# A change to a kernel

A Trainium2 kernel in raw Bass. Each change is traced through the code before it is run; then its result is given, and at the end why.

## The inputs

From the reference program:

~~~python
kernel_name = 'mk_macaron_d1_jaxref_r4_24a286'
~~~

The reference program's inputs, by name, type and shape:

~~~text
L0_attn_x: float32 [2, 2048, 256]
L0_attn_Wq: float32 [256, 256]
L0_attn_bq: float32 [256]
L0_attn_Wk: float32 [256, 256]
L0_attn_bk: float32 [256]
L0_attn_Wv: float32 [256, 256]
L0_attn_bv: float32 [256]
L0_attn_Wo: float32 [256, 256]
L0_attn_bo: float32 [256]
L0_ffn_gate_w: float32 [16, 256]
L0_ffn_Wg: float32 [16, 512, 256]
L0_ffn_Wu: float32 [16, 512, 256]
L0_ffn_Wd: float32 [16, 256, 512]
L0_ffn_Ws_g: float32 [512, 256]
L0_ffn_Ws_u: float32 [512, 256]
L0_ffn_Ws_d: float32 [256, 512]
~~~

## The kernel

This version passes the check below. Parts that the changes do not touch are left out, as marked.

~~~python
from contextlib import ExitStack
import numpy as np
B, S, D = 2, 2048, 256
N = B * S
P = 128
NT = N // P
TPB = S // P
NQ = NT // 4
E, F = 16, 512
CAP = S * 2 // E
H, HD = 16, 16
VW = HD + 1
DC = D // P
FC = F // P
ROW = D + E
WQ = 16
EPS = 1e-5
SAFE_NORMS = 14000.0
XQ_AT = 100 * 1024
EARLY = 2
# ... lines 21 to 27 stand in the diff
NBITS = 30
ROWS_RING = 4
def by_quad_of(a):
    return a.rearrange("(q t p) d -> q p t d", t=4, p=P)
def nc_at(nc):
# ... lines 33 to 35 left out
        self.sem, self.by, self.base, self.total = sem, by, 0, 0
# ... lines 37 to 39 left out
    def done(self, ins):
        self.part(ins, self.by)
# ... lines 42 to 44 left out
    def at(self, n):
        return self.sem, self.base + int(n * self.by)
    def wait(self, eng, n):
        if n > 0:
            eng.wait_ge(*self.at(n))
# ... lines 50 to 52 left out
        self.at = {n: k for k, n in enumerate(names)}
# ... lines 54 to 58 left out
    def wait(self, eng, name, i, d=0):
        v = self.value(name, i, d)
        if isinstance(v, int) and v <= 0:
            return
        eng.wait_ge(self.sem, v)
    def done(self, ins, name):
        assert self.names[self.next] == name, (self.names[self.next], name)
        self.next = (self.next + 1) % self.K
        ins.then_inc(self.sem, 1)
# ... lines 68 to 87 left out
        self.mode, self.S, self.V, self.P, self.free = None, 0, 0, 0, 0
        self.exps, self.scored, self.valued, self.masked = [], [], [], []
        self.ended, self.begin = {}, None
        self.before, self.step = None, None
# ... lines 92 to 96 left out
        o.mode, o.S, o.V, o.P, o.free = self.mode, self.S, self.V, self.P, self.free
        o.exps, o.scored, o.valued, o.masked = list(self.exps), list(self.scored), list(self.valued), list(self.masked)
        o.ended = dict(self.ended)
        o.before, o.step = self, step
# ... lines 101 to 107 left out
        self.ring, self.source, self.share, self.mask_of, self.masks, self.frees = ring, source, share, mask_of, masks, frees
# ... lines 109 to 124 left out
        u, at = o.S, o.pe
# ... lines 126 to 142 left out
        at = max(o.pe, o.exps[self.source[i]] + self.FREED)
# ... lines 144 to 170 left out
        n.pe, n.mode, n.P, n.free = max(o.pe + self.DRAIN, o.bank[j % 2]) + self.PIECE, "P", k + 1, w
# ... lines 172 to 223 left out
class Program:
# ... lines 225 to 235 left out
        self.table = dram("token_table", [N, ROW])
        self.qk = [dram(n, [B * H * 2 * HD, S]) for n in ("q_rows", "k_rows")]
        self.shift = dram("shift", [B * H, 2, S])
    def counter(self, name, by=1):
# ... lines 240 to 243 left out
        at = self.nc.sbuf_base + -self.nc.sbuf_base % 32
# ... lines 245 to 269 left out
    def load_constants(self, st):
        nc, ALU = self.nc, self.ALU
        self.ident = st.sb("ident", [P, P])
# ... lines 273 to 299 left out
        with self.scope() as t, nc.Block() as blk:
            raw, gate = t.sb("raw", [P, 2 * P]), t.sb("gate_raw", [P, DC, E])
            s_in, s_id, s_gate, s_cast = self.own.sem("in"), self.own.sem("ident_in"), self.own.sem("gate_in"), self.own.sem("cast")
            @blk.sync
            def _(sp):
# ... lines 305 to 307 left out
                sp.dma_start(self.ident[:, :], self.ins["c_ident"]).then_inc(s_id, 16)
                sp.dma_start(raw[:, :], self.ins["c_masks"]).then_inc(s_in, 16)
# ... lines 310 to 316 left out
            def _(dve):
# ... lines 318 to 321 left out
                for k, m in enumerate((self.tri, self.ones)):
                    dve.tensor_copy(m[:, :], raw[:, k * P:(k + 1) * P])
# ... lines 324 to 330 left out
                for tt in range(TPB):
                    dve.tensor_scalar(self.token_of[:, tt, :], self.place.to_broadcast([P, E]), float(tt * P), None, ALU.add)
# ... lines 333 to 336 left out
    def ffn(self, x, out, first=0, ready=0, lead=False):
        nc, ALU, ACT, AX, bass = self.nc, self.ALU, self.ACT, self.AX, self.bass
        f32, f32r, bf16 = self.f32, self.f32r, self.bf16
        J, NI, W = NQ, NQ + E, 4 * P
        KN = 6
        with self.scope() as t, nc.Block() as blk:
# ... lines 343 to 347 left out
            raw = [t.sb("raw_g", [P, DC, F]), t.sb("raw_u", [P, DC, F])]
            columns_at = [region(f"columns{h}", 32 * KB) for h in range(2)]
            raw.append(t.sb("raw_d", [P, FC, D]))
# ... lines 351 to 353 left out
            XT = [columns_at[h]("XT", [P, J, DC, W], f32r) for h in range(2)]
            wts = [weights_at[k]("wts", [P, 6, DC * F], f32r) for k in range(2)]
            xn_all = weights_at[0]("xn", [P, KN, 4, D], f32)
            hT = [hidden_at(f"hT{h}", [P, 2, FC, W], f32r, 16 * KB * h) for h in range(2)]
            xq_all = hidden_at("xq", [P, J, 4, D], f32)
            gl, hf = t.sb("gl", [P, 2, W]), t.sb("hf", [P, 2, W])
            eo = t.sb("eo", [P, 2, 4, D])
# ... lines 361 to 366 left out
            std, rstd, shift = (t.sb(n_, [P, 2, 4]) for n_ in ("std", "rstd", "shift"))
# ... lines 368 to 371 left out
            pD = t.ps("pD", [P, 2, 2, D])
# ... lines 373 to 375 left out
                           for k, o in ((0, 0), (0, NT * E), (1, 0)))
            lgT = spare[:, 1, NT * E:NT * E + W]
            pL = lambda b: pD[:, b, :, :].rearrange("p r d -> p (r d)")
            by_tile = lambda b: (pX, pC)[b][:, :].rearrange("p (t h e) -> p t e h", h=2, e=E)
            pT = lambda q, c: pGU[:, 2 * (q % 2) + c, :]
# ... lines 381 to 387 stand in the diff
            def xn(q):
# ... lines 389 to 394 stand in the diff
            column = lambda s: s if s < J else s % 2
            sig = self.counter
            s_x = [sig(f"x{q}", 16) for q in range(J)]
            s_raw = [sig(f"raw{w}", 16) for w in range(3)]
            s_stored = [sig(f"stored{k}", 16) for k in range(KN)]
# ... lines 400 to 404 left out
            s_lg, s_lgT = sig("pe_lg"), sig("act_lgT")
            s_LT, s_L, s_turned, s_T, s_G, s_U, s_D, s_tot, s_rpe = (sig("pe_" + n_) for n_ in
                ("LT", "L", "rows", "T", "G", "U", "D", "tot", "route"))
            s_std, s_xn, s_xh, s_ex, s_gelu, s_hh, s_wh = (sig("act_" + n_) for n_ in
                ("std", "xn", "xh", "ex", "gelu", "hh", "wh"))
            s_st6, s_mv, s_rstd, s_shift, s_xl, s_soft, s_rowed, s_mul, s_hl, s_ev, s_wl, s_wt, s_dif, s_cnt, s_v, s_go, s_hot, s_idx = (
                sig("dve_" + n_) for n_ in ("stats", "mv", "rstd", "shift", "xl", "soft", "rows", "mul", "hl", "ev", "wl", "wt",
                                            "dif", "cnt", "route", "go", "hot", "idx"))
            s_wls = sig("pool_wl")
            s_Dq, s_evq = sig("pe_last_D"), sig("dve_last_ev")
            own_bank = lambda q: (pD[:, 0, 0, :], pX[:, 0:D], pD[:, 1, 0, :], pC[:, 0:D])[q]
            hooks = [(1, h) for h in "cfg"] + [(s, h) for s in range(2, J + 1) for h in "abcdefg"]
            search = {at: n for n, at in enumerate(hooks[:NBITS])}
            TE = TPB * E
            G = P // WQ
            NG = E // G
            FAR, ROUND = 4096.0, float(3 << 22)
# ... lines 422 to 447 left out
            def grouped(v, mask):
                with nc.allow_low_precision(reason="counts up to four"):
                    link(v, v.tensor_reduce(in_group[:, :, :, :].rearrange("p b g e -> p (b g) e"),
                                            mask[:, :, :, :].rearrange("p b (g r) e -> p (b g) e r", r=TG), AX.X, ALU.add))
            def thresholds(v):
                s_go.done(v.tensor_scalar(diag[:, :], self.pick, best[:, :].bitcast(f32), None, ALU.mult))
# ... lines 454 to 463 left out
            def needed(v):
                v.wait_ge(*s_rpe.at(2))
                s_go.done(v.tensor_scalar(need[:, :, :], by_expert, -1.0, float(CAP), ALU.mult, ALU.add))
            def select(v):
# ... lines 468 to 472 left out
                link(v, v.tensor_tensor(flat(fits), flat(fits), flat(eq), ALU.mult))
                link(v, v.tensor_tensor(flat(sel), flat(fits), flat(gt), ALU.add))
                grouped(v, sel)
                s_go.bump(v)
            def slots(v):
                v.wait_ge(*s_rpe.at(4))
                link(v, v.scalar_tensor_tensor(rank, flat(sel), -FAR, pC[:, :], ALU.mult, ALU.add))
                link(v, v.tensor_scalar(rank, rank, FAR - 1.0, None, ALU.add))
                link(v, v.tensor_scalar(quot, rank, 1.0 / WQ, 0.5 / WQ - 0.5, ALU.mult, ALU.add))
            def digits(v):
                link(v, v.tensor_scalar(quot, quot, ROUND, None, ALU.add))
# ... lines 484 to 501 left out
            def columns_of(v, b):
# ... lines 503 to 505 left out
                cols = own[:, b, :, :, :].rearrange("p n w g -> p (n w) g")
# ... lines 507 to 509 left out
            def rows_of(v):
                v.wait_ge(*s_rpe.at(7))
                link(v, v.tensor_tensor(mine, pC[:, :].rearrange("p (c w g) -> p c w g", w=8, g=G),
                                        self.own_column.unsqueeze(1).unsqueeze(3).to_broadcast([P, B * NG * 2, 8, G]), ALU.mult))
                link(v, v.tensor_reduce(found[:, :, :, :, :].rearrange("p b n h g -> p (b n h) g"),
                                        mine.rearrange("p c w g -> p c g w"), AX.X, ALU.add))
                for b in range(B):
                    m = v.tensor_scalar(idx[:, :, b, :].rearrange("p (n g) h -> p n h g", g=G), found[:, b, :, :, :],
                                        float(b * S), None, ALU.add)
                s_idx.done(m)
# ... lines 520 to 562 left out
            tv, xv, ov = quads(self.table[:, 0:D]), quads(x), quads(out)
            shared_src = [self.ins[n_].rearrange("(c p) f -> p c f", p=P) for n_ in ("WsgT", "WsuT", "WsdT")]
            expert_src = [self.ins[n_].rearrange("e (c p) f -> e p c f", p=P) for n_ in ("WgT", "WuT", "WdT")]
            def split_hi(a, k, w):
                s_wh.done(a.activation(weight(k, w, 0), raw[w][:, :, :], ACT.Copy))
            def split_lo(eng, k, w, by):
                by.done(eng.tensor_tensor(weight(k, w, 1), raw[w][:, :, :], weight(k, w, 0).bitcast(f32), ALU.subtract))
            @blk.sync
            def _(sp):
                def load_x(q):
                    s_x[q].done(sp.dma_start(xq(q), xv[q]))
                def load_weight(e, w):
                    s_wl.wait(sp, 3 * (e - 1) + w + 1)
                    s_raw[w].done(sp.dma_start(raw[w][:, :, :], expert_src[w][e]))
# ... lines 577 to 579 left out
                for q in range(J):
                    if q >= first and not ready:
                        load_x(q)
                for w in range(3):
                    s_raw[w].done(sp.dma_start(raw[w][:, :, :], shared_src[w]))
                if ready:
                    for k in range(4):
                        self.s_out[k].wait(sp, 2)
# ... lines 588 to 590 left out
                for w in range(3):
                    s_wls.wait(sp, w + 1)
                    s_raw[w].done(sp.dma_start(raw[w][:, :, :], expert_src[w][0]))
                with nc.allow_non_contiguous_dma(reason="64-byte rows"):
                    for b in range(B):
                        for j in range(4):
                            s_scores.part(sp.dma_start(self.table[:, D:ROW].rearrange("(b j t p) e -> b j p t e", b=B, t=4, p=P)[b][j],
# ... lines 598 to 618 left out
            def _(t_):
                def turn_x(q):
                    if q >= ready:
                        t_.wait_ge(*s_xn.at(q - ready + 1))
                    elif q < AHEAD:
                        t_.wait_ge(*self.s_ahead.at(q + 1))
                    else:
                        t_.wait_ge(*self.s_norm.at(q + 1))
                    s_xh.wait(t_, 2 * (q - 1))
# ... lines 628 to 634 stand in the diff
                    b, r = q // 4, q % 4
                    for c in range(DC):
                        for h in range(2):
                            m = t_.matmul(pL(b), self.gate[:, c, (3 - r) * 2 * E:(3 - r) * 2 * E + P], XT[h][:, q, c, :],
                                          start=(r, c, h) == (0, 0, 0), stop=(r, c, h) == (3, DC - 1, 1))
                    s_L.done(m)
                def turn_logits(b):
                    t_.wait_ge(*s_lgT.at(b + 1))
                    for j in range(4):
                        m = t_.transpose((pX, pC)[b][:, j * P:(j + 1) * P], lgT[:, j * P:(j + 1) * P], self.ident[:, :])
# ... lines 645 to 653 left out
                def gu(s, f, hook={}):
                    i = s - 1
                    n, k, col = 4 * i + f, slot(i), column(i)
                    if f == 0:
                        s_xl.wait(t_, 2 * max(i + 1, J))
                        if i < J:
                            t_.wait_ge(*s_wls.at(2))
                        else:
                            s_wl.wait(t_, 3 * (i - J) + 2)
                    for w, (ps, user, by) in enumerate(((pG, s_gelu, s_G), (pU, s_mul, s_U))):
                        user.wait(t_, n - 1)
                        for c in range(DC):
                            cols = slice(f * P, (f + 1) * P)
                            m = self.product3(t_, ps(f % 2), weight(k, w, 0)[:, c, cols], weight(k, w, 1)[:, c, cols],
                                              XT[0][:, col, c, :], XT[1][:, col, c, :], c == 0, c == DC - 1)
                            if c == DC - 1:
# ... lines 670 to 672 left out
                def rows_down(d, q, c, to):
                    k = slot(d)
                    rows_ = slice(q * P, (q + 1) * P)
                    return self.product3(t_, to, hT[0][:, d % 2, c, rows_], hT[1][:, d % 2, c, rows_],
                                         weight(k, 2, 0)[:, c, :], weight(k, 2, 1)[:, c, :], c == 0, c == FC - 1)
                def down(s, h, hook={}):
                    d = s - 2
                    if h == 0:
                        t_.wait_ge(*s_hl.at(4 * (d + 1)))
                        if d < J:
                            t_.wait_ge(*s_wls.at(3))
# ... lines 684 to 707 left out
                def turn(item, c):
                    if c == 0:
                        s_rows[item % 2].wait(t_, (item - J) // 2 + 1)
                    if item > J:
                        s_xl.wait(t_, 2 * (item - 1) + c + 1)
# ... lines 713 to 762 left out
            def _(a):
                def deviation(q):
                    n = q - ready
                    a.wait_ge(*s_mv.at(n + 1))
                    s_rstd.wait(a, n - 1)
                    s_std.done(a.activation(std[:, n % 2, :], mv[:, n % 2, :, 1], ACT.Sqrt, bias=self.eps[:, :]))
                def normalize(q):
                    n = q - ready
                    a.wait_ge(*s_shift.at(n + 1))
                    if ready:
                        s_LT.wait(a, ring(q) + 1 if ring(q) < AHEAD else 0)
                    elif q >= KN:
                        s_stored[q % KN].wait(a, 1)
                        s_LT.wait(a, q - KN + 1)
                    for j in range(4):
                        m = a.activation(xn(q)[:, j, :], xq(q)[:, j, :], ACT.Identity, bias=shift[:, n % 2, j:j + 1],
                                         scale=rstd[:, n % 2, j:j + 1])
                    s_xn.done(m)
                def columns(q):
                    a.wait_ge(*s_LT.at(q + 1))
                    for c in range(DC):
                        s_xh.done(a.activation(XT[0][:, q, c, :], pT(q, c), ACT.Copy))
                def gathered(item):
                    s_U.wait(a, 4 * (item - 1))
                    for c in range(DC):
                        s_T.wait(a, 2 * (item - J) + c + 1)
                        s_xh.done(a.activation(XT[0][:, column(item), c, :], turned(c), ACT.Copy))
# ... lines 790 to 793 left out
                def exps(b):
                    a.wait_ge(*s_dif.at(b + 1))
                    tiles = slice(b * TPB, (b + 1) * TPB)
# ... lines 797 to 807 left out
                def split(item, w):
                    s_raw[w].wait(a, item - J + 2)
                    if item == J:
                        a.wait_ge(*s_LT.at(J))
                        for k in range(KN):
                            s_stored[k].wait(a, kept[k])
                    elif w < 2:
                        s_U.wait(a, 4 * (item - 1))
                    else:
# ... lines 817 to 832 stand in the diff
                else:
                    deviation(0)
                    for q in range(J + 1):
                        if q < J:
                            normalize(q)
                        if q + 1 < J:
                            deviation(q + 1)
                        if q >= 1:
                            columns(q - 1)
# ... lines 842 to 849 left out
                a.wait_ge(*s_xn.at(J - ready))
# ... lines 851 to 865 left out
                if lead:
# ... lines 867 to 869 left out
                    s_wh.done(a.activation(self.lead_w[0][:, :, :], self.qkv_raw[:, :, :], ACT.Copy))
# ... lines 871 to 873 left out
            def _(v):
                def statistics(q):
                    n = q - ready
                    if not ready:
                        v.wait_ge(*s_x[q].at(1))
                    s_mv.wait(v, n - 1)
                    for j in range(4):
                        m = v.bn_stats(st6[:, n % 2, j, :], xq(q)[:, j, :])
                    s_st6.done(m)
                    v.wait_ge(*s_st6.at(n + 1))
                    s_std.wait(v, n - 1)
                    s_shift.wait(v, n - 1)
                    self.settle(v)
                    for j in range(4):
                        m = v.bn_aggr(mv[:, n % 2, j, :], st6[:, n % 2, j, :])
                    s_mv.done(m)
                def scale(q):
                    n = q - ready
                    v.wait_ge(*s_std.at(n + 1))
                    s_xn.wait(v, n - 1)
                    s_rstd.done(v.reciprocal(rstd[:, n % 2, :], std[:, n % 2, :]))
                    v.wait_ge(*s_rstd.at(n + 1))
                    s_shift.done(v.scalar_tensor_tensor(shift[:, n % 2, :], mv[:, n % 2, :, 0], -1.0, rstd[:, n % 2, :],
                                                        ALU.mult, ALU.mult))
                def low_columns(q):
                    for c in range(DC):
                        v.wait_ge(*s_xh.at(2 * q + c + 1))
                        s_xl.done(v.tensor_tensor(XT[1][:, q, c, :], pT(q, c), XT[0][:, q, c, :].bitcast(f32), ALU.subtract))
# ... lines 902 to 908 left out
                def softmax_out(b):
# ... lines 910 to 915 left out
                    s_soft.done(v.tensor_tensor(scores[:, :, b, :, :], ex[:, ts, :].rearrange("p (t j) e -> p j t e", j=4), total, ALU.mult))
                def decide(n):
                    v.wait_ge(*s_tot.at(n + 1))
                    link(v, v.scalar_tensor_tensor(drop[:, :], pC[:, 0:1], float(CAP), self.powers[:, n:n + 1], ALU.is_lt, ALU.mult))
# ... lines 920 to 923 left out
                def side(s, h):
                    n = search.get((s, h))
                    if n is not None:
# ... lines 927 to 930 left out
                        with nc.allow_low_precision(reason="counts up to 512"):
                            s_cnt.done(v.tensor_scalar(ge[:, :], rows[:, :, :].rearrange("p j k -> p (j k)"), cand[:, :].bitcast(f32),
                                                       None, ALU.is_ge, ALU.add, accum_out=cnt[:, :]))
# ... lines 934 to 939 left out
                def mul(s, f):
# ... lines 941 to 945 left out
                    s_mul.done(v.tensor_tensor(hf[:, f % 2, :], gl[:, f % 2, :], pU(f % 2), ALU.mult))
# ... lines 947 to 950 left out
                def gathered(item):
                    for c in range(DC):
                        v.wait_ge(*s_xh.at(2 * item + c + 1))
                        s_xl.done(v.tensor_tensor(XT[1][:, column(item), c, :], turned(c),
                                                  XT[0][:, column(item), c, :].bitcast(f32), ALU.subtract))
                def evacuate(s, h):
# ... lines 957 to 966 left out
                    for r in range(2):
                        q = 2 * h + r
                        if d < J:
                            m = v.scalar_tensor_tensor(eo[:, k, q, :], pD[:, h, r, :], 0.5, eo[:, k, q, :], ALU.mult, ALU.add)
                        else:
                            m = v.tensor_scalar(eo[:, k, q, :], pD[:, h, r, :], wt[:, k, q:q + 1], 0.5, ALU.mult, ALU.mult)
                    s_ev.done(m)
                def evacuate_last(d):
# ... lines 975 to 977 left out
                    for q in range(4):
                        v.wait_ge(*s_Dq.at(q + 1))
                        s_evq.done(v.tensor_scalar(eo[:, k, q, :], own_bank(q), wt[:, k, q:q + 1], 0.5,
                                                   ALU.mult, ALU.mult))
                def gate_weights(item):
                    s_ev.wait(v, 2 * (item - 1))
                    col = xr[:, item % 2, :, :].rearrange("p q w -> p w q")[:, D + item - J:D + item - J + 1, :]
                    s_wt.done(v.tensor_copy(wt[:, item % 2, :].unsqueeze(1), col))
                def split(item, w):
# ... lines 987 to 1006 stand in the diff
                            statistics(q)
                        if q >= 3:
                            low_columns(q - 3)
                        if q < J:
                            scale(q)
# ... lines 1012 to 1080 left out
                if lead:
                    self.counter("proj_w", 16).wait(v, 2)
                    s_wh.wait(v, 3 * (E + 1) + 1)
# ... lines 1084 to 1099 left out
                    s_shift.done(v.scalar_tensor_tensor(self.lead[:, 1, :], mv[:, J % 2, :, 0], -1.0, self.lead[:, 0, :],
                                                        ALU.mult, ALU.mult))
                    s_shift.wait(v, J + 1)
            @blk.gpsimd
            def _(g):
                def gather(item):
                    k, e = item % 2, item - J
# ... lines 1107 to 1111 left out
                    for q in range(4):
                        s_rows[k].part(g.indirect_dma_start(xr[:, k, q, :], None, self.table[:, :],
                                                            bass.IndirectOffsetOnAxis(rows_[:, q:q + 1], 0)), 16)
                def scatter(item):
                    k, e = item % 2, item - J
# ... lines 1117 to 1122 left out
                    for q in range(4):
                        if item == NI - 1:
                            g.wait_ge(*s_evq.at(q + 1))
                            self.settle(g)
                        elif q % 2 == 0:
                            g.wait_ge(*s_ev.at(2 * item + q // 2 + 1))
                            self.settle(g)
                        sent = g.indirect_dma_start(out, bass.IndirectOffsetOnAxis(rows_[:, q:q + 1], 0), eo[:, k, q, :],
                                                    None, compute_op=ALU.add)
                        if item == NI - 1 and q < 2:
                            s_so[q].done(sent)
                        else:
                            s_sc[k].part(sent, 16)
                def split_shared(w):
                    if ready:
                        s_raw[w].wait(g, 1)
                        s_wh.done(g.tensor_copy(weight(1, w, 0), raw[w][:, :, :]))
                    s_wh.wait(g, w + 1)
                    n = weight(1, w, 0).shape[1] // 2
                    for half in range(2):
                        part = slice(half * n, (half + 1) * n)
# ... lines 1144 to 1152 stand in the diff
                    s_stored[ring(q)].done(g.dma_start(tv[q], xn(q)))
# ... lines 1154 to 1160 stand in the diff
                    if d == J - 3:
                        g.wait_ge(*s_idx.at(1))
                        g.wait_ge(*s_scores.at(1))
                        for k in range(KN):
                            s_stored[k].wait(g, kept[k])
# ... lines 1166 to 1174 left out
    def projections(self, st, x):
        nc, ALU, ACT, bass, AX = self.nc, self.ALU, self.ACT, self.bass, self.AX
        f32, f32r, bf16, sig = self.f32, self.f32r, self.bf16, self.counter
        J, W, KS = NQ, 4 * P, ROWS_RING
        with self.scope() as t, nc.Block() as blk:
# ... lines 1180 to 1183 left out
            xq_ring = t.sb("xq", [P, 2, 4, D])
            xq = lambda q: xq_ring[:, q % 3 - 1, :, :] if q > 1 and q % 3 else self.lead_x[q % 3][:, :, :]
            xn = t.sb("xn", [P, 2, 4, D])
            st6, mv = t.sb("st6", [P, 2, 4, 6]), t.sb("mv", [P, 2, 4, 2])
            std, rstd, shift = (t.sb(n_, [P, 2, 4]) for n_ in ("std", "rstd", "shift"))
            rstd_of = lambda q: rstd[:, q % 2, :] if q else self.lead[:, 0, :]
            shift_of = lambda q: shift[:, q % 2, :] if q else self.lead[:, 1, :]
            xT = [self.sk_at(f"xT{h}", [P, 2, DC, W], f32r, (16 + 8 * h) * 1024) for h in range(2)]
# ... lines 1192 to 1200 left out
            pX = t.ps("pX", [P, DC, W])
            pQ = t.ps("pQ", [P, 3, W])
            pV = t.ps("pV", [P, 2, 2, D])
# ... lines 1204 to 1210 left out
            s_std, s_xn, s_xh, s_sq, s_hi, s_ve = (sig("proj_act_" + n_) for n_ in ("std", "xn", "xh", "sq", "hi", "v"))
            s_set, s_st6, s_mv, s_rstd, s_shift, s_xl, s_turn, s_norm, s_top, s_flag = (
                sig("proj_dve_" + n_) for n_ in ("set", "stats", "mv", "rstd", "shift", "xl", "turn", "norm", "top", "flag"))
# ... lines 1214 to 1256 left out
            def _(t_):
# ... lines 1258 to 1264 left out
                def rows(n):
# ... lines 1266 to 1268 left out
                    for c in range(DC):
                        cols = slice(k * P, (k + 1) * P)
# ... lines 1271 to 1273 left out
                def first_rows():
                    cols = slice(0, P)
# ... lines 1276 to 1324 left out
            def _(a):
                def deviation(q):
                    a.wait_ge(*s_mv.at(q))
                    s_rstd.wait(a, q - 2)
                    s_std.done(a.activation(std[:, q % 2, :], mv[:, q % 2, :, 1], ACT.Sqrt, bias=self.eps[:, :]))
                def normalize(q):
                    s_shift.wait(a, q)
                    s_T.wait(a, 2 * (q - 1))
                    for j in range(4):
                        m = a.activation(xn[:, q % 2, j, :], xq(q)[:, j, :], ACT.Identity, bias=shift_of(q)[:, j:j + 1],
                                         scale=rstd_of(q)[:, j:j + 1])
                        if q == 0 and j < 3:
                            s_n0.done(m)
                    s_xn.done(m)
                def columns(q):
                    s_V.wait(a, 2 * (q - 1))
                    for c in range(DC):
                        a.wait_ge(*s_T.at(2 * q + c + 1))
                        s_xh.done(a.activation(xT[0][:, q % 2, c, :], pX[:, c, :], ACT.Copy))
# ... lines 1344 to 1382 left out
            def _(v):
                def statistics(q):
                    if q == 1:
                        v.wait_ge(*s_x1.at(0))
                    else:
                        s_x[q % 3].wait(v, q // 3 + (q % 3 == 2))
                    s_mv.wait(v, q - 2)
                    for j in range(4):
                        m = v.bn_stats(st6[:, q % 2, j, :], xq(q)[:, j, :])
                    s_st6.done(m)
                    v.wait_ge(*s_st6.at(q))
                    s_std.wait(v, q - 2)
                    s_shift.wait(v, q - 2)
                    self.settle(v)
                    for j in range(4):
                        m = v.bn_aggr(mv[:, q % 2, j, :], st6[:, q % 2, j, :])
                    s_mv.done(m)
                def scale(q):
                    v.wait_ge(*s_std.at(q))
                    s_xn.wait(v, q - 1)
                    s_rstd.done(v.reciprocal(rstd[:, q % 2, :], std[:, q % 2, :]))
                    v.wait_ge(*s_rstd.at(q))
                    s_shift.done(v.scalar_tensor_tensor(shift[:, q % 2, :], mv[:, q % 2, :, 0], -1.0, rstd[:, q % 2, :],
                                                        ALU.mult, ALU.mult))
                def low_columns(q):
                    for c in range(DC):
                        v.wait_ge(*s_xh.at(2 * q + c + 1))
                        s_xl.done(v.tensor_tensor(xT[1][:, q % 2, c, :], pX[:, c, :], xT[0][:, q % 2, c, :].bitcast(f32), ALU.subtract))
# ... lines 1411 to 1490 left out
    def exact_shift(self):
# ... lines 1492 to 1494 left out
        with self.scope() as t, nc.Block() as blk:
# ... lines 1496 to 1498 left out
            ident = t.sb("ident", [P, P], self.bf16)
# ... lines 1500 to 1508 left out
            s_mask, s_ident, s_again = self.own.sem("mask"), self.own.sem("ident"), self.own.sem("again")
# ... lines 1510 to 1519 left out
            def _(sp):
                def run(sp):
# ... lines 1522 to 1534 left out
                    for h in range(4):
                        sp.dma_start(self.shift_rows(0, h), self.shift[h]).then_inc(s_again, 16)
# ... lines 1537 to 1547 left out
            def _(v):
                def run(v):
                    v.tensor_copy(ident[:, :], self.ident[:, :]).then_inc(s_ident, 1)
                    v.sem_inc(s_go, 1)
                    def head(b, h):
# ... lines 1553 to 1563 left out
                        dve_h.done(v.tensor_scalar(halves[:, 0, :], pM[:, 0:P], -1.0, None, ALU.mult), "hi")
                        dve_h.wait(v, "hi", h)
                        dve_h.done(v.scalar_tensor_tensor(halves[:, 1, :], pM[:, 0:P], -1.0,
                                                          halves[:, 0, :].bitcast(self.f32), ALU.mult, ALU.subtract), "lo")
# ... lines 1568 to 1572 left out
            def _(t_):
                def run(t_):
                    t_.wait_ge(s_mask, 2)
                    t_.wait_ge(s_ident, 1)
                    def head(b, h):
                        with t_.Fori(0, TPB) as q:
                            dve_t.wait(t_, "query", h * TPB + q)
                            for c in range(S // 512):
                                o = pS[:, c * 512:(c + 1) * 512]
                                t_.matmul(o, qc[:, :], ka[:, c * 512:(c + 1) * 512], start=True, stop=False)
                                m = t_.matmul(o, ident[:, :], mask[:, bass.ds(q * -P + (OFF + c * 512), 512)],
# ... lines 1584 to 1586 left out
                        pe_h.done(t_.transpose(pM[:, 0:P], mx[:, :], self.ident[:, :]), "turned")
                    heads(t_, head)
                guarded(t_, run)
    def load_head(self, sp, g, hh, cols, loaded):
# ... lines 1591 to 1595 left out
        for a_, dst in enumerate((self.sq, self.sk)):
            for lo, n in ((0, 2 * HD), (2 * HD, HD)) if a_ == 0 else ((0, HD), (HD, 2 * HD)):
                loaded.part(sp.dma_start(dst[base + lo:base + lo + n, k, pair, cols].bitcast(self.f32),
                                         self.head_rows(a_, head // H)[0:n, head % H, cols]), 16)
# ... lines 1600 to 1602 left out
        at = 64 * (hh % 2) + 3 * HD
        return self.sq[at:at + 2, g % 2, hh // 2, :].bitcast(self.f32)
    def load_shift(self, sp, g, hh):
        self.s_ld[g % 2][hh // 2].part(sp.dma_start(self.shift_rows(g, hh), self.shift[g * 4 + hh]), 16)
    def attention(self, x, out):
        nc, ALU, ACT, bass = self.nc, self.ALU, self.ACT, self.bass
        f32, f32r, sig = self.f32, self.f32r, self.counter
        NG, GH = B * H // 4, 4
        QB = S // 512
# ... lines 1612 to 1614 left out
        RING = 3
        with self.scope() as t, nc.Block() as blk:
            sq, sk, vres = self.sq, self.sk, self.vres
            pr = t.sb("pr", [P, 4 * NR, 512])
            prs = t.sb("prs", [P, 2, 6, 512])
# ... lines 1620 to 1625 stand in the diff
            seed = t.sb("seed", [P, 4], self.i32)
            wo = [t.sb(f"wo{h}", [P, DC, D], f32r) for h in range(2)]
            bias, bias_v = t.sb("bias", [P, D]), t.sb("bias_v", [P, DC])
            turned_at = self.region(t, "turned", 4 * 1024)
            yT = [turned_at(f"yT{h}", [P, 512], f32r, 2048 * h) for h in range(2)]
            raw = turned_at("raw", [P, DC, D], f32)
            pS = t.ps("pS", [P, RING, 2, 512])
            pO = t.ps("pO", [P, 2, 512])
            blocks = [(g, qb) for g in range(NG) for qb in range(QB)]
# ... lines 1635 to 1667 left out
            quads = ([(m, c) for c in range(DC) for m in range(QB)] + [(m, c) for c in range(DC) for m in range(QB, 2 * QB)])
            last_of = lambda m, c: ((m // QB) * GB + 2 * c + 1) * QB + m % QB
# ... lines 1670 to 1687 left out
            def quiet(w, span):
                while taken & set(range(w, w + span)):
                    w += 1
                taken.update(range(w, w + span))
                return w
            taken = {w + d for at in (ends_at, split_at) for w in at for d in range(3)} | set(piece_at)
            heads_at = {over[g - 2] - RING: g for g in range(2, NG)}
            stats_at, root_at, norm_at, store_at, table_at = {}, {}, {}, {}, {}
            for m in range(READY):
# ... lines 1697 to 1702 stand in the diff
            bias_at = {}
            for m in range(2 * QB):
                behind = [w + 2 for w, mc in split_at.items() if mc == (m - 1, 0)]
                bias_at[quiet(max([BIASED, *behind] + ([table_at_of[m - QB] + TURNED] if m >= QB else [])), 2)] = m
            assert all(w < next(s_ for s_, mc in split_at.items() if mc == (m, 0)) for w, m in bias_at.items())
            ahead_at = over[NG - 2] - 1
            assert max(table_at) < NW and len(heads_at) == NG - 2
# ... lines 1710 to 1712 left out
            self.s_out = s_out = [sig(f"attn_out{k}", 16) for k in range(4)]
            self.s_table, self.s_ahead = sig("attn_table", 16), sig("attn_ahead", 16)
            s_ln, self.s_norm = sig("attn_dve_ln"), sig("attn_dve_norm")
            s_ones = sig("attn_dve_ones")
            table = by_quad_of(self.table[:, 0:D])
            s_S, s_O, s_piece = (sig("attn_pe_" + n_) for n_ in ("S", "O", "piece"))
            s_exp = sig("attn_act_exp")
            s_mask = sig("attn_pool_mask")
            s_copy, s_rs, s_y, s_yq, s_free, s_yT, s_wh, s_xb = (sig("attn_dve_" + n_) for n_ in
                ("copy", "rs", "y", "yq", "free", "yT", "w", "xb"))
# ... lines 1723 to 1728 stand in the diff
                    s_xin[m % 4].done(sp.dma_start(mine_of(m), by_quad(x)[m]))
                def store(m):
                    sp.wait_ge(*s_free.at(place[m, 1, 1] + 1))
                    s_out[m % 4].done(sp.dma_start(by_quad(out)[m], mine_of(m)))
                for hh in range(GH):
                    self.load_head(sp, 0, hh, slice(S // 2, S), self.s_rest)
                sp.wait_ge(*s_ones.at(1))
                for hh in range(GH):
                    self.load_head(sp, 1, hh, slice(0, S), self.s_ld[1][hh // 2])
                    self.load_shift(sp, 1, hh)
                s_w.done(sp.dma_start(raw[:, :, :], self.ins["WoT"].rearrange("(c p) f -> p c f", p=P)))
# ... lines 1740 to 1744 left out
                    residual(m)
                def heads(g):
                    sp.wait_ge(*s_S.at(over[g - 2] + 1))
                    for hh in range(GH):
                        self.load_head(sp, g, hh, slice(0, S), self.s_ld[g % 2][hh // 2])
# ... lines 1750 to 1756 stand in the diff
                for w in range(NW):
                    if w in heads_at:
                        heads(heads_at[w])
                    if w in store_at:
                        store(store_at[w])
                    if w in table_at:
                        normalized(table_at[w])
                    if w == ahead_at:
                        sp.wait_ge(*s_S.at(over[NG - 2] + 1))
                        for q in range(AHEAD):
                            self.s_ahead.done(sp.dma_start(self.xn_ahead[:, q, :, :], table[q]))
                for m in range(READY, 8):
                    store(m)
            @blk.tensor
            def _(t_):
                def operands(j, kt, h, e, lo):
                    g, qb = blocks[j]
                    rows = slice(64 * e, 64 * e + KR)
                    return sk[rows, g % 2, h, kt * P:(kt + 1) * P], sq[rows, g % 2, h, lo:(qb + 1) * 512]
                arrived = set()
                def here(j, h):
                    g = blocks[j][0]
                    if (g, h) not in arrived:
                        arrived.add((g, h))
                        self.s_ld[g % 2][h].wait(t_, g // 2 + 1)
                    if (g, blocks[j][1]) == (0, QB // 2) and "rest" not in arrived:
                        arrived.add("rest")
                        t_.wait_ge(*self.s_rest.at(1))
                def scores(u):
# ... lines 1786 to 1794 left out
                    else:
                        j, kt = a_, 4 * blocks[a_][1]
                        parts = [(b_, 1, slice(0, 384)), (b_, 3, slice(384, 512))] if b_ < 2 else [(h, 2, slice(256 * h, 256 * h + 256)) for h in range(2)]
                        for h, c, cols in parts:
                            here(j, h)
                            for e in range(2):
                                key, query = operands(j, kt + c, h, e, blocks[j][1] * 512 + c * P)
                                m = t_.matmul(to[:, e, cols], key, query, start=True, stop=True)
# ... lines 1803 to 1826 left out
                def project(m_, c, r):
                    t_.wait_ge(*s_wh.at(2))
# ... lines 1829 to 1885 left out
            def _(v):
                blocks_of = lambda a_: a_.rearrange("p (k d) -> p k d", d=2 * HD)
                flat = lambda a_: a_.rearrange("p k d -> p (k d)")
                def turn(j, part=slice(0, 512)):
# ... lines 1890 to 1892 left out
                def heads_of(j, part=slice(0, 16), again=0):
# ... lines 1894 to 1904 left out
                    s_y.done(v.tensor_tensor(yb[:, c, qb, part, of:of + HD], blocks_of(tO[:, :])[:, part, 0:HD],
                                             rs[:, j % 2, part].unsqueeze(2).to_broadcast([P, part.stop - part.start, HD]), ALU.mult))
                def split(m, c, part=slice(0, 512), again=0):
# ... lines 1908 to 1913 left out
                    s_yq.done(v.transpose(yq[:, part], flat(yb[:, c, m % QB, :, :])[:, part]))
                    v.wait_ge(*s_yq.at(k + 1 + again))
                    s_yT.done(v.tensor_scalar(yT[0][:, part], yq[:, part], bias_v[:, c:c + 1], None, ALU.add))
                    v.wait_ge(*s_yT.at(2 * k + 1 + 2 * again))
                    s_yT.done(v.scalar_tensor_tensor(yT[1][:, part], yq[:, part], bias_v[:, c:c + 1], yT[0][:, part].bitcast(f32),
                                                     ALU.add, ALU.subtract))
                def with_bias(m):
                    s_xin[m % 4].wait(v, m // 4 + 1)
                    v.wait_ge(*s_b.at(2))
                    s_xb.done(v.tensor_tensor(mine_of(m), mine_of(m), bias[:, :].unsqueeze(1).to_broadcast([P, 4, D]), ALU.add))
                def add(m, c, r):
# ... lines 1925 to 1928 left out
                    two = acc[:, 4 * (m % QB) + 2 * r:4 * (m % QB) + 2 * r + 2, :]
                    from_ = at_end(m, c, r) if (m, c, r) in late else pO[:, piece_behind[m, c, r] % 2, :]
                    s_free.done(v.tensor_tensor(two, from_.rearrange("p (t d) -> p t d", d=D), two, ALU.add))
# ... lines 1932 to 1936 left out
                def statistics(m):
                    v.wait_ge(*s_free.at(place[m, 1, 1] + 1))
                    for j in range(4):
                        i = v.bn_stats(st6[:, j, :], mine_of(m)[:, j, :])
                    link(i)
                    self.settle(v)
                    for j in range(4):
                        i = v.bn_aggr(mv[:, j, :], st6[:, j, :])
                    link(i)
                def inverse_root():
                    link(v.tensor_scalar(var[:, :], mv[:, :, 1], EPS, None, ALU.add))
                    link(v.tensor_scalar(half_var[:, :], var[:, :], -0.5, None, ALU.mult))
                    link(v.tensor_scalar(seed[:, :], var[:, :].bitcast(self.i32), 1, None, ALU.logical_shift_right))
                    link(v.tensor_scalar(root[:, :].bitcast(self.i32), seed[:, :], -1.0, float(0x5f3759df), ALU.mult, ALU.add))
                    for _ in range(4):
                        link(v.tensor_tensor(square[:, :], root[:, :], root[:, :], ALU.mult))
                        link(v.tensor_tensor(square[:, :], square[:, :], half_var[:, :], ALU.mult))
# ... lines 1954 to 1962 stand in the diff
                    if n in stats_at:
                        statistics(stats_at[n])
                    if n in root_at:
                        inverse_root()
                    if n in norm_at:
                        normalize(norm_at[n])
                    if n == 60:
                        v.wait_ge(*s_w.at(1))
                        s_wh.done(v.tensor_copy(wo[0][:, :, :], raw[:, :, :]))
                        v.wait_ge(*s_wh.at(1))
                        s_wh.done(v.tensor_tensor(wo[1][:, :, :], raw[:, :, :], wo[0][:, :, :].bitcast(f32), ALU.subtract))
# ... lines 1974 to 1976 left out
                    if n in piece_at:
                        add(*piece_at[n])
# ... lines 1979 to 1986 left out
                for again in range(2):
                    turn(j, slice(256 * again, 256 * again + 256))
                for again in range(2):
                    heads_of(j, slice(8 * again, 8 * again + 8), again)
                    split(*quads[-1], slice(256 * again, 256 * again + 256), again)
                for piece in late:
                    add(*piece)
    def attn(self, x, out):
        sig = self.counter
# ... lines 1996 to 2011 left out
def build(nc, ins, out):
    prog = Program(nc, ins, out)
    with prog.scope() as st:
# ... lines 2015 to 2018 left out
        prog.ffn(prog.x2, out, ready=READY)
# ... lines 2020 to 2024 left out
    be = np.arange(B * E)
# ... lines 2026 to 2063 left out
~~~

## The check

Each version is built for the chip and then run in the instruction-level simulator with its race detector on. The run must end, and the outputs must be finite and agree with the reference within bounds. A version can fail by a data race, a semaphore race, a deadlock, NaN or inf, wrong values, a read of memory that it has not written, or a refusal by the build. The simulator fills memory that was never written with NaN and refuses most reads of bytes that still belong to an earlier tile. The race detector takes semaphore waits and drains, with what follows from them, as order. Queue order serves between TensorE's matmuls and transposes, except in the row-tile case below; on another engine it does not order a compute instruction's write after an earlier compute instruction's read, whatever the distance. It also counts as data races, when nothing orders them, two engines on one PSUM bank and 32-partition quadrant, reads included; two matmuls from different row tiles of one tiling mode into one bank and quadrant; and two Pool instructions in which different Q7 cores both read or both write the same 16 partitions, the cores being counted from each operand's start partition. A wait on an engine's compute instruction covers its earlier compute instructions. Most reads of SBUF or PSUM bytes last written under another tensor's name are refused, padding included.

## Change 1, to the kernel above

~~~diff
--- before.py
+++ after.py
@@ -21,7 +21,7 @@
 WARM = 128
 LEAD_AT = 16 * 1024
 QKV_AT = 216 * 1024
-AHEAD, READY = 4, 5
+AHEAD, READY, APART = 4, 7, 6
 LOADS = 30
 BIASED = 62
 TURNED = 16
@@ -381,7 +381,7 @@
             pG, pU = (lambda b: pGU[:, b, :]), (lambda b: pGU[:, 2 + b, :])
             turned = lambda c: (pX, pC)[c][:, :]
             held = lambda q: self.acc[:, 4 * (q % 4):4 * (q % 4) + 4, :]
-            ring = lambda q: (q - (ready > 0)) % KN
+            ring = lambda q: (q - ready + AHEAD if ready else q) % KN
             kept = [sum(ring(q) == k for q in range(ready, J)) for k in range(KN)]
             def xq(q):
                 return held(q) if ready else (self.first_x if q < first else xq_all)[:, q, :, :]
@@ -389,6 +389,10 @@
                 if q < ready:
                     return self.xn_ahead[:, q, :, :] if q < AHEAD else held(q)
                 return xn_all[:, ring(q), :, :]
+            def row(q, j, cols):
+                if q == APART and q < ready:
+                    return self.apart[:, j // 2, :].rearrange("p (t d) -> p t d", d=D)[:, j % 2, cols]
+                return xn(q)[:, j, cols]
             def weight(k, w, h):
                 return wts[k][:, 2 * w + h, :].rearrange("p (c f) -> p c f", c=FC if w == 2 else DC)
             slot = lambda s: 1 if s < J else s % 2
@@ -628,7 +632,7 @@
                     s_xl.wait(t_, 2 * (q - 1))
                     for j in range(4):
                         for c in range(DC):
-                            m = t_.transpose(pT(q, c)[:, j * P:(j + 1) * P], xn(q)[:, j, c * P:(c + 1) * P], self.ident[:, :])
+                            m = t_.transpose(pT(q, c)[:, j * P:(j + 1) * P], row(q, j, slice(c * P, (c + 1) * P)), self.ident[:, :])
                     s_LT.done(m)
                 def logits(q):
                     t_.wait_ge(*s_xl.at(2 * (q + 1)))
@@ -817,16 +821,13 @@
                         s_D.wait(a, 2 * (item - 1))
                     split_hi(a, slot(item), w)
                 if ready:
-                    deviation(ready)
-                    columns(0)
-                    deviation(ready + 1)
-                    normalize(ready)
-                    columns(1)
-                    normalize(ready + 1)
-                    deviation(ready + 2)
-                    columns(2)
-                    normalize(ready + 2)
-                    for q in range(3, J):
+                    for q in range(ready, J):
+                        deviation(q)
+                        if q > ready:
+                            normalize(q - 1)
+                        columns(q - ready)
+                    normalize(J - 1)
+                    for q in range(J - ready, J):
                         columns(q)
                         if q == J - 2:
                             logits_out(0)
@@ -987,20 +988,16 @@
                     s_wh.wait(v, 3 * (item - J + 1) + w + 1)
                     split_lo(v, slot(item), w, s_wl)
                 if ready:
-                    statistics(ready)
-                    statistics(ready + 1)
-                    scale(ready)
-                    low_columns(0)
-                    scale(ready + 1)
-                    statistics(ready + 2)
-                    low_columns(1)
-                    scale(ready + 2)
-                    for q in range(2, J):
+                    for q in range(ready, J):
+                        statistics(q)
+                        scale(q)
+                        low_columns(q - ready)
+                    for q in range(J - ready, J):
                         low_columns(q)
                     softmax_in(0)
                     for k in range(4):
                         self.s_out[k].wait(v, 2)
-                    v.wait_ge(*self.s_table.at(READY))
+                    v.wait_ge(*self.s_table.at(READY + 1))
                 else:
                     for q in range(J + 3):
                         if q < J:
@@ -1144,9 +1141,9 @@
                         m = g.tensor_tensor(weight(1, w, 1)[:, part, :], raw[w][:, part, :], weight(1, w, 0)[:, part, :].bitcast(f32),
                                             ALU.subtract)
                     s_wls.done(m)
+                if ready:
+                    split_shared(0)
                 for q in range(ready, J):
-                    if ready:
-                        split_shared(q - ready)
                     g.wait_ge(*s_xn.at(q - ready + 1))
                     if not ready and q >= KN:
                         s_stored[q % KN].wait(g, 1)
@@ -1154,7 +1151,9 @@
                     if not ready and 5 <= q <= 7:
                         split_shared(q - 5)
                 if ready:
-                    g.wait_ge(*self.s_table.at(READY))
+                    split_shared(1)
+                    split_shared(2)
+                    g.wait_ge(*self.s_table.at(READY + 1))
                 for d in range(J):
                     g.wait_ge(*s_ev.at(2 * (d + 1)))
                     s_so[d % 2].done(g.dma_start(ov[d], eo[:, d % 2, :, :]))
@@ -1620,6 +1619,7 @@
             tO, yq = t.sb("tO", [P, 512]), t.sb("yq", [P, 512])
             rs = t.sb("rs", [P, 2, 16])
             yb = self.rows_at("yb", [P, DC, QB, 16, 2 * HD], f32)
+            self.apart = yb[:, :, APART % QB, :, :].rearrange("p c k d -> p c (k d)")
             self.acc = acc = self.rows_at("acc", [P, TPB, D], f32, 16 * 1024)
             st6, mv = t.sb("st6", [P, 4, 6]), t.sb("mv", [P, 4, 2])
             var, half_var, root, square, shift = (t.sb(n_, [P, 4]) for n_ in ("var", "half_var", "root", "square", "shift"))
@@ -1697,6 +1697,10 @@
                 store_at[done_at[m] + 1] = m
                 stats_at[quiet(max([done_at[m] + 1, *(w + 4 for w in root_at)]), 2)] = m
                 root_at[quiet(max([w + 2 for w in (*stats_at, *norm_at)]), 4)] = m
+                if m == APART:
+                    norm_at[quiet(max(root_at) + 4, 1)] = m
+                    table_at[max(norm_at) + 1] = m
+                    continue
                 norm_at[quiet(max(max(root_at) + 5, done_at[m] + 14, *(w + LOADS for w in heads_at if w <= done_at[m] < w + LOADS)), 2)] = m
                 table_at[max(norm_at) + 3] = m
             table_at_of = {m: w for w, m in table_at.items()}
@@ -1723,6 +1727,7 @@
             split_no = {mc: k for k, mc in enumerate(quads)}
             by_quad = by_quad_of
             mine_of = lambda m: acc[:, 4 * (m % QB):4 * (m % QB) + 4, :]
+            rows_of = lambda m, j: self.apart[:, j // 2, (j % 2) * D:(j % 2) * D + D] if m == APART else mine_of(m)[:, j, :]
             @blk.sync
             def _(sp):
                 def residual(m):
@@ -1750,7 +1755,11 @@
                         self.load_shift(sp, g, hh)
                 def normalized(m):
                     sp.wait_ge(*self.s_norm.at(m + 1))
-                    self.s_table.done(sp.dma_start(table[m], mine_of(m)))
+                    if m == APART:
+                        for c in range(DC):
+                            self.s_table.done(sp.dma_start(table[m][:, 2 * c:2 * c + 2, :], self.apart[:, c, :].rearrange("p (t d) -> p t d", d=D)))
+                    else:
+                        self.s_table.done(sp.dma_start(table[m], mine_of(m)))
                     if m < 4:
                         sp.wait_ge(*self.s_table.at(m + 1))
                         residual(4 + m)
@@ -1954,9 +1963,10 @@
                         link(v.scalar_tensor_tensor(root[:, :], square[:, :], 1.5, root[:, :], ALU.add, ALU.mult))
                     link(v.scalar_tensor_tensor(shift[:, :], mv[:, :, 0], -1.0, root[:, :], ALU.mult, ALU.mult))
                 def normalize(m):
-                    s_out[m % 4].wait(v, m // 4 + 1)
+                    if m != APART:
+                        s_out[m % 4].wait(v, m // 4 + 1)
                     for j in range(4):
-                        i = v.tensor_scalar(mine_of(m)[:, j, :], mine_of(m)[:, j, :], root[:, j:j + 1], shift[:, j:j + 1], ALU.mult, ALU.add)
+                        i = v.tensor_scalar(rows_of(m, j), mine_of(m)[:, j, :], root[:, j:j + 1], shift[:, j:j + 1], ALU.mult, ALU.add)
                     self.s_norm.done(i)
                 s_ones.done(v.memset(sk[:, 1, :, :].bitcast(f32), 1.0))
                 for n in range(NW):
~~~

### Trace

1. The hunks, in order.
   - Constants: `READY` 5 to 7, `APART = 6` new.
   - `ring`: in the second ffn it becomes `(q - ready + AHEAD) % KN`, which moves the `xn_all` slot.
   - `row(q, j, cols)`: new view that reads quad 6 from `self.apart`; `turn_x` uses it.
   - ACT and DVE prologues: rewritten as loops over `range(ready, J)`, then `range(J - ready, J)`.
   - `s_table` waits become `READY + 1`.
   - Pool: one `split_shared` before the table store, two after.
   - Attention: `self.apart` is `yb[:, :, 2]`. Quad 6 gets its own schedule branch, two table DMAs, an out-of-place normalize and no `s_out` wait.

2. Ring. With J = NQ = 8 and ready = 7, only q = 7 is computed in the second ffn. `ring(7) = (7 - 7 + 4) % 6 = 4`, and `kept = [0,0,0,0,1,0]`. Does writing slot 4 hit the preloaded quads? `s_LT.wait(a, ring(q) + 1 if ring(q) < AHEAD else 0)` gives 0, so there is no wait. `AHEAD` quads are slots 0 to 3. The old formula gave q = 5 slot 4, also unwaited, so that slot was already treated as free. The first ffn has ready = 0, where `q % KN` is the old value. The later `s_stored[k].wait(a, kept[k])` waits for one store, on slot 4, and Pool's `s_stored[ring(q)].done` issues exactly one there. Closed.

3. ACT and DVE prologues with ready = 7.
   - ACT: deviation(7), columns(0), normalize(7), then columns(1) to columns(7), with `logits_out(0)` after columns(6).
   - DVE: statistics(7), scale(7), low_columns(0), then low_columns(1) to low_columns(7).
   - Is there a cycle? deviation(7) waits `s_mv` 1, from the first DVE call. scale(7) waits `s_std` 1, from ACT's first call. columns(0) waits `s_LT` 1, which PE gives after `s_ahead` 1. low_columns(0) waits `s_xh` 1. normalize(7) waits `s_shift` 1, already issued.
   - PE turn_x(1) waits 0, and turn_x(2) waits `s_xh` 2 and `s_xl` 2, both from quad 0.
   - turn_x(7) waits `s_xn.at(7 - 7 + 1)`, given by normalize(7), which stands before columns(1). No cycle.
   - All eight quads pass through both columns and low_columns once, so `s_xh` and `s_xl` reach 16. `a.wait_ge(*s_xn.at(J - ready))` asks for 1, and 1 is given.

4. `s_norm`. turn_x(4), (5) and (6) wait 5, 6 and 7. Attention's `for m in range(READY)` schedules seven normalizes, each with one `s_norm.done(i)`. `s_norm` is on the last of four DVE instructions, and a wait on it covers the earlier three. Closed.

5. `s_table`. Quads 0 to 5 give one increment each and quad 6 gives two (DC = 2), so the total is 8. `self.s_table.at(READY + 1)` is at(8), a value of 128 above base. Could an in-flight DMA fill an earlier wait? `self.s_table.at(m + 1)` is used only for m < 4, where SP blocks after each, so nothing else is in flight. The final wait asks for the whole total, so partial engine increments cannot satisfy it, as the Trainium skill's DMA page requires. Closed.

6. Layout of `apart`. `yb` is [P, 2, 4, 16, 32] f32. Slice 2 is [P, 2, 16, 32] and becomes [P, 2, 512], with each last run contiguous.
   - Writer: tile j goes to `apart[:, j // 2, (j % 2) * D:...]`; j = 3 gives row 1, columns 256 to 511.
   - Reader `row`: `[:, j // 2, :]` split as (t d), then `j % 2`. The same bytes.
   - DMA: c = 1 sends t = 0, 1 to `table[m][:, 2:4, :]`, which are tiles 2 and 3. It agrees.
   - Every partition step is dim 0, dtypes are f32, and the bytes are under the name `yb` for writer and reader.

7. Is `yb[:, :, 2]` free when normalize(6) writes it? `last_of(6, 1) = ((1) * 4 + 2 + 1) * 4 + 2 = 30`. Block 31 is (7, 3) and writes only qb 3. The last reader is `s_yq.done(v.transpose(yq[:, part], flat(yb[:, c, m % QB, :, :])[:, part]))` for (6, 0) and (6, 1). Queue order does not order this DVE write after that DVE read. The next line is `v.wait_ge(*s_yq.at(k + 1 + again))`, on DVE itself, so both reads are complete before the DVE proceeds. statistics(6) then waits `s_free.at(place[6, 1, 1] + 1)`. Closed by the `s_yq` wait.

8. Dropped `s_out` wait. For m = 6 the only destination is `apart`; `mine_of(6)`, acc tiles 8 to 11, is only read, as is the store's source. These two reads, by DVE and by a DMA from SBUF, do not race. `root` and `shift` are written through `link` in inverse_root. For m = 5 the wait on `s_out[1]` at 2 stays, with the store scheduled at `done_at[5] + 1`, ahead of its table window. Final stores: `range(READY, 8)` leaves store(7) only; stores 5 and 6 moved into windows. Each `s_out[k]` still gets 2.

9. Schedule of quads 5 and 6. Root(6) lies at least 2 windows behind norm(5), norm(6) at least 4 behind root(6), and table(6) one window after norm(6). Keys in `table_at` cannot meet: table(5) is norm(5) + 3, while table(6) is at least norm(5) + 7. Does it fit before NW? Block 31 has 24 full-score units and a few diagonal ones, in which split, pieces and about ten windows of statistics must fit. `assert max(table_at) < NW` guards it; `piece_at`, `done_at` and `late` are left out, so the exact margin cannot be formed.

10. Pool. split_shared(0), wait `s_xn` 1, store quad 7 from slot 4, split_shared(1), split_shared(2). `s_wh` and `s_wls` still come in w order. `s_xn` 1 needs only ACT, DVE and PE turn 0, none of which waits on Pool. SP's `s_wls.wait(sp, w + 1)` is met later, without a cycle.

11. Does ffn overwrite `apart` before PE and the table DMA have read it? The region declarations of ffn are left out. `hT` is the visible hidden tile of matching size (16 KB per half, as `yb` and `acc` are). DVE waits `s_table` total 8 after low_columns(7), which itself implies `s_LT` 8; only afterwards does `mul` run and feed the hidden tiles. That orders such an overlay. Whether `spare`, written by `logits_out(0)` earlier, touches these bytes is not shown; no printed line places it there.

12. Weighing. Counts, layout, the prologues' wait graph and the yb reuse all close. The riskiest new access is DVE normalize(6) writing `yb[:, :, 2]`, closed by `v.wait_ge(*s_yq.at(k + 1 + again))`. The remaining risks are the window fit and the unseen overlays. A pass is forecast.

Verdict before the run: it passes the check (chance of passing: 79 in 100).

### Result

The version failed with a semaphore race.

~~~text
SemaphoreRace: Activation (I-18965) increments semaphore 148:49_act_wh from 55 to 56 and is not ordered after Pool (I-21206)'s wait for it >= 55, which can be met by Pool (I-21204) (incremented it to 55) and also by this update: on hardware the wait may pass after either.
~~~

## Trying a fix

The message says that Activation's increment of act_wh to 56 is not ordered after Pool's wait for 55, which Pool I-21204 met. In the second ffn, `split_shared` increments `s_wh` on Pool three times, then waits for `w + 1`; 55 is likely the third, for w = 2. ACT's `split(J, 0)` adds the next. It waits for the second `raw[0]` load, which needs `s_wls` 1 but not 3, for `s_LT` and for `s_stored`. Before the change the last table store followed all three splits, so `kept` ordered ACT. The change issues quad 7's store after `split_shared(0)` alone, leaving the split at 2 unordered against ACT. A repair must put both before something ACT awaits. Placing them before the store restores the edge without a new wait, still behind `s_xn`.

~~~diff
--- before.py
+++ after.py
@@ -1146,4 +1146,7 @@
                 for q in range(ready, J):
                     g.wait_ge(*s_xn.at(q - ready + 1))
+                    if ready:
+                        split_shared(1)
+                        split_shared(2)
                     if not ready and q >= KN:
                         s_stored[q % KN].wait(g, 1)
@@ -1152,6 +1155,4 @@
                         split_shared(q - 5)
                 if ready:
-                    split_shared(1)
-                    split_shared(2)
                     g.wait_ge(*self.s_table.at(READY + 1))
                 for d in range(J):
~~~

ACT's wait on `s_stored[4]` now follows all three Pool waits on `s_wh`, so every later increment is ordered behind them. With `READY` at 7 the loop runs once, so counts stay the same. The three shared loads precede every SP wait shown after them and none needs the store, so no cycle is visible. The splits keep their place behind `s_xn`, adding no earlier write. The remaining risk is a second fault in the overlays or the moved quad 6 that this race hid. Chance of passing: 81 in 100.

The patched version passed the check.

The run confirms that both splits ahead of the quad 7 store close the race; the patched version was not run on a chip. It cures the fault, giving up the store's early issue, ahead of the splits at 1 and 2. "A repair must put both before something ACT awaits" is false: a separate counter for Pool's copies, with DVE's offset adjusted, would also do. "Likely the third" rests partly on left-out lines.

## Why change 1 failed

The deciding rule is the race detector's: an increment that a wait did not count must be ordered after that wait, or after the increments that it counted. The message names the missing order after the wait, and Pool I-21204 as the increment that was counted. Queue order on Pool does not bind ACT. Before the change, the completion of the last table store, through `s_stored`, protected these lines.

On a chip the early pass is possible. Harm is unclear: each core reads back its own partitions, the Trainium skill's GPSIMD page warns only about a different core's, and DVE's cumulative counts still imply the needed ACT copy. Not run.

The trace in hindsight. Step 10 went wrong. It said "`s_wh` and `s_wls` still come in w order", which is true of Pool alone, and did not ask who else increments `s_wh`. The printed `split_hi` does. Listing ACT's gates in `split(J, 0)` would have shown that `s_stored[k].wait(a, kept[k])` was the only one that had reached past `split_shared(2)`.

Step 2 counted the single quad 7 store correctly but did not ask what else its completion had ordered. Step 3 checked the prologues for cycles, not for lost order. Step 12 then named only the window fit and the unseen overlays as remaining risks. The patched version passed, so neither of those failed the check. The counts `last_of` = 30 and `s_table` = 8 recount correctly.

To carry over. When a DMA is moved ahead of other work on its queue, list who waits for its completion and which semaphore waits that completion had ordered. Check especially a counter that two engines increment.
